# Order of the vector engine's per-slot work that carries the scan state from one chunk to the next

A Trainium2 kernel in raw Bass, reviewed for correctness before it was run.

## The reference

~~~python
import numpy as np
import jax
import jax.numpy as jnp
def _softmax(x, axis=-1):
    return jax.nn.softmax(x, axis=axis)
def _gelu(x):
    return jax.nn.gelu(x, approximate=True)
def _silu(x):
    return jax.nn.silu(x)
def _sigmoid(x):
    return jax.nn.sigmoid(x)
def _layernorm(x, axis=-1, eps=1e-05):
    m = jnp.mean(x, axis=axis, keepdims=True)
    v = jnp.var(x, axis=axis, keepdims=True)
    return (x - m) / jnp.sqrt(v + eps)
def _scatter_add(tgt, idx, src, axis=0):
    return tgt.at[idx].add(src)
def _segment_sum(src, seg, n):
    return jax.ops.segment_sum(src, seg, n)
kernel_name = 'mk_seq_preln_d1_jaxref_r4_6215c9'
def setup_inputs(seed: int=0):
    np.random.seed(seed)
    _w = jnp.asarray
    def _L0_attn_setup():
        import jax, jax.numpy as jnp
        import numpy as np
        D_MODEL, D_STATE, D_CONV, EXPAND = (256, 16, 4, 2)
        D_INNER = EXPAND * D_MODEL
        BATCH, SEQ = (2, 512)
        def _forward(x, in_proj_w, conv_w, conv_b, dt_w, dt_b, A_log, D, B_w, C_w, out_w):
            xz = x @ in_proj_w.T
            xc, z = jnp.split(xz, 2, axis=-1)
            h = jnp.transpose(xc, (0, 2, 1))
            h = jnp.pad(h, ((0, 0), (0, 0), (D_CONV - 1, 0)))
            h = jax.lax.conv_general_dilated(h, conv_w, (1,), 'VALID', dimension_numbers=('NCH', 'OIH', 'NCH'))
            h = h + conv_b[None, :, None]
            u = jnp.transpose(h, (0, 2, 1))
            dt = jnp.clip(jax.nn.sigmoid(u @ dt_w.T + dt_b), 0.0001, 1.0)
            A = -jnp.exp(A_log)
            Bm = u @ B_w.T
            Cm = u @ C_w.T
            u_t = jnp.transpose(u, (1, 0, 2))
            dt_t = jnp.transpose(dt, (1, 0, 2))
            B_t = jnp.transpose(Bm, (1, 0, 2))
            C_t = jnp.transpose(Cm, (1, 0, 2))
            def step(state, inp):
                ut, dtt, bt, ct = inp
                dA = jnp.exp(jnp.clip(dtt[:, :, None] * A, -5.0, 5.0))
                dB = dtt[:, :, None] * bt[:, None, :] * ut[:, :, None]
                state = dA * state + dB + 1e-06
                y = jnp.sum(state * ct[:, None, :], axis=-1) + D * ut
                return (state, y)
            state0 = jnp.zeros((x.shape[0], D_INNER, D_STATE), x.dtype)
            _, ys = jax.lax.scan(step, state0, (u_t, dt_t, B_t, C_t))
            y = jnp.transpose(ys, (1, 0, 2))
            y = y * jax.nn.silu(z)
            return y @ out_w.T
        key = jax.random.key(seed)
        ks = jax.random.split(key, 10)
        inv = lambda n: 1.0 / np.sqrt(n)
        return {'x': jax.random.normal(ks[0], (BATCH, SEQ, D_MODEL), jnp.float32), 'in_proj_w': jax.random.uniform(ks[1], (2 * D_INNER, D_MODEL), jnp.float32, -inv(D_MODEL), inv(D_MODEL)), 'conv_w': jax.random.uniform(ks[2], (D_INNER, D_INNER, D_CONV), jnp.float32, -inv(D_INNER * D_CONV), inv(D_INNER * D_CONV)), 'conv_b': jax.random.uniform(ks[3], (D_INNER,), jnp.float32, -inv(D_INNER * D_CONV), inv(D_INNER * D_CONV)), 'dt_w': jax.random.uniform(ks[4], (D_INNER, D_INNER), jnp.float32, -inv(D_INNER), inv(D_INNER)), 'dt_b': jax.random.uniform(ks[5], (D_INNER,), jnp.float32, -inv(D_INNER), inv(D_INNER)), 'A_log': jax.random.normal(ks[6], (D_INNER, D_STATE), jnp.float32) * 0.01, 'D': jnp.ones((D_INNER,), jnp.float32), 'B_w': jax.random.uniform(ks[7], (D_STATE, D_INNER), jnp.float32, -inv(D_INNER), inv(D_INNER)), 'C_w': jax.random.uniform(ks[8], (D_STATE, D_INNER), jnp.float32, -inv(D_INNER), inv(D_INNER)), 'out_w': jax.random.uniform(ks[9], (D_MODEL, D_INNER), jnp.float32, -inv(D_INNER), inv(D_INNER))}
    _L0_attn_in = _L0_attn_setup()
    def _L0_ffn_setup():
        import jax, jax.numpy as jnp
        import numpy as np
        B, S, H = (2, 1024, 256)
        E, K, I = (8, 2, 352)
        key = jax.random.key(seed)
        ks = jax.random.split(key, 9)
        sc = 0.02
        return {'hidden_states': jax.random.normal(ks[0], (B, S, H), jnp.float32), 'gate_w': jax.random.normal(ks[1], (E, H), jnp.float32) * sc, 'w_gate': jax.random.normal(ks[2], (E, H, I), jnp.float32) * sc, 'w_up': jax.random.normal(ks[3], (E, H, I), jnp.float32) * sc, 'w_down': jax.random.normal(ks[4], (E, I, H), jnp.float32) * sc, 'sw_gate': jax.random.normal(ks[5], (H, I), jnp.float32) * sc, 'sw_up': jax.random.normal(ks[6], (H, I), jnp.float32) * sc, 'sw_down': jax.random.normal(ks[7], (I, H), jnp.float32) * sc, 'shared_gate_w': jax.random.normal(ks[8], (1, H), jnp.float32) * sc}
    _L0_ffn_in = _L0_ffn_setup()
    _d = {'L0_attn_x': _L0_attn_in['x'], 'L0_attn_in_proj_w': _L0_attn_in['in_proj_w'], 'L0_attn_conv_w': _L0_attn_in['conv_w'], 'L0_attn_conv_b': _L0_attn_in['conv_b'], 'L0_attn_dt_w': _L0_attn_in['dt_w'], 'L0_attn_dt_b': _L0_attn_in['dt_b'], 'L0_attn_A_log': _L0_attn_in['A_log'], 'L0_attn_D': _L0_attn_in['D'], 'L0_attn_B_w': _L0_attn_in['B_w'], 'L0_attn_C_w': _L0_attn_in['C_w'], 'L0_attn_out_w': _L0_attn_in['out_w'], 'L0_ffn_gate_w': _L0_ffn_in['gate_w'], 'L0_ffn_w_gate': _L0_ffn_in['w_gate'], 'L0_ffn_w_up': _L0_ffn_in['w_up'], 'L0_ffn_w_down': _L0_ffn_in['w_down'], 'L0_ffn_sw_gate': _L0_ffn_in['sw_gate'], 'L0_ffn_sw_up': _L0_ffn_in['sw_up'], 'L0_ffn_sw_down': _L0_ffn_in['sw_down'], 'L0_ffn_shared_gate_w': _L0_ffn_in['shared_gate_w']}
    _x0 = _d['L0_attn_x']
    _d['L0_attn_x'] = jax.random.normal(jax.random.fold_in(jax.random.key(seed), 1), (8, 1024, 256), dtype=_x0.dtype)
    del _x0
    return _d
def reference(L0_attn_x, L0_attn_in_proj_w, L0_attn_conv_w, L0_attn_conv_b, L0_attn_dt_w, L0_attn_dt_b, L0_attn_A_log, L0_attn_D, L0_attn_B_w, L0_attn_C_w, L0_attn_out_w, L0_ffn_gate_w, L0_ffn_w_gate, L0_ffn_w_up, L0_ffn_w_down, L0_ffn_sw_gate, L0_ffn_sw_up, L0_ffn_sw_down, L0_ffn_shared_gate_w):
    def _L0_attn_ref(x, in_proj_w, conv_w, conv_b, dt_w, dt_b, A_log, D, B_w, C_w, out_w):
        import jax, jax.numpy as jnp
        import numpy as np
        D_MODEL, D_STATE, D_CONV, EXPAND = (256, 16, 4, 2)
        D_INNER = EXPAND * D_MODEL
        BATCH, SEQ = (2, 512)
        def _forward(x, in_proj_w, conv_w, conv_b, dt_w, dt_b, A_log, D, B_w, C_w, out_w):
            xz = x @ in_proj_w.T
            xc, z = jnp.split(xz, 2, axis=-1)
            h = jnp.transpose(xc, (0, 2, 1))
            h = jnp.pad(h, ((0, 0), (0, 0), (D_CONV - 1, 0)))
            h = jax.lax.conv_general_dilated(h, conv_w, (1,), 'VALID', dimension_numbers=('NCH', 'OIH', 'NCH'))
            h = h + conv_b[None, :, None]
            u = jnp.transpose(h, (0, 2, 1))
            dt = jnp.clip(jax.nn.sigmoid(u @ dt_w.T + dt_b), 0.0001, 1.0)
            A = -jnp.exp(A_log)
            Bm = u @ B_w.T
            Cm = u @ C_w.T
            u_t = jnp.transpose(u, (1, 0, 2))
            dt_t = jnp.transpose(dt, (1, 0, 2))
            B_t = jnp.transpose(Bm, (1, 0, 2))
            C_t = jnp.transpose(Cm, (1, 0, 2))
            def step(state, inp):
                ut, dtt, bt, ct = inp
                dA = jnp.exp(jnp.clip(dtt[:, :, None] * A, -5.0, 5.0))
                dB = dtt[:, :, None] * bt[:, None, :] * ut[:, :, None]
                state = dA * state + dB + 1e-06
                y = jnp.sum(state * ct[:, None, :], axis=-1) + D * ut
                return (state, y)
            state0 = jnp.zeros((x.shape[0], D_INNER, D_STATE), x.dtype)
            _, ys = jax.lax.scan(step, state0, (u_t, dt_t, B_t, C_t))
            y = jnp.transpose(ys, (1, 0, 2))
            y = y * jax.nn.silu(z)
            return y @ out_w.T
        return _forward(x, in_proj_w, conv_w, conv_b, dt_w, dt_b, A_log, D, B_w, C_w, out_w)
    def _L0_ffn_ref(hidden_states, gate_w, w_gate, w_up, w_down, sw_gate, sw_up, sw_down, shared_gate_w):
        import jax, jax.numpy as jnp
        import numpy as np
        B, S, H = (2, 1024, 256)
        E, K, I = (8, 2, 352)
        b, s, h = hidden_states.shape
        x = hidden_states.reshape(-1, h)
        logits = jnp.einsum('th,eh->te', x, gate_w)
        probs = jax.nn.softmax(logits.astype(jnp.float32), axis=-1)
        topk_w, topk_i = jax.lax.top_k(probs, K)
        topk_w = topk_w / jnp.sum(topk_w, axis=-1, keepdims=True)
        combine = jnp.sum(jax.nn.one_hot(topk_i, E, dtype=topk_w.dtype) * topk_w[..., None], axis=1)
        combine = combine.astype(x.dtype)
        g = jnp.einsum('th,ehi->eti', x, w_gate)
        u = jnp.einsum('th,ehi->eti', x, w_up)
        eo = jnp.einsum('eti,eih->eth', jax.nn.silu(g) * u, w_down)
        out = jnp.einsum('te,eth->th', combine, eo)
        sg = jax.nn.sigmoid(jnp.einsum('th,oh->to', x, shared_gate_w))
        so = jax.nn.silu(x @ sw_gate) * (x @ sw_up) @ sw_down
        out = out + sg * so
        return out.reshape(b, s, h)
    x = L0_attn_x
    x = x + _L0_attn_ref(_layernorm(x, axis=-1), L0_attn_in_proj_w, L0_attn_conv_w, L0_attn_conv_b, L0_attn_dt_w, L0_attn_dt_b, L0_attn_A_log, L0_attn_D, L0_attn_B_w, L0_attn_C_w, L0_attn_out_w)
    x = x + _L0_ffn_ref(_layernorm(x, axis=-1), L0_ffn_gate_w, L0_ffn_w_gate, L0_ffn_w_up, L0_ffn_w_down, L0_ffn_sw_gate, L0_ffn_sw_up, L0_ffn_sw_down, L0_ffn_shared_gate_w)
    return x
_drawn_inputs = setup_inputs
def setup_inputs(seed=0):
    import zlib
    import numpy as np
    out = dict(_drawn_inputs(seed))
    spreads = {'L0_attn_D': (1.0, 0.6)}
    factors = {'L0_attn_conv_b': 8.0,
     'L0_attn_dt_w': 8.0,
     'L0_attn_dt_b': 8.0,
     'L0_attn_A_log': 8.0,
     'L0_attn_B_w': 8.0,
     'L0_attn_C_w': 8.0,
     'L0_ffn_gate_w': 4.6,
     'L0_ffn_w_gate': 4.048,
     'L0_ffn_w_up': 4.013,
     'L0_ffn_w_down': 4.004,
     'L0_ffn_sw_gate': 5.691,
     'L0_ffn_sw_up': 5.641,
     'L0_ffn_sw_down': 5.638,
     'L0_ffn_shared_gate_w': 8.0}
    for name, (base, spread) in spreads.items():
        noise = np.random.default_rng([zlib.crc32(name.encode()), seed]).standard_normal(out[name].shape)
        drawn = base * np.exp(spread * noise) if base else spread * noise
        out[name] = jnp.asarray(drawn.astype(out[name].dtype))
    for name, factor in factors.items():
        out[name] = (out[name] * factor).astype(out[name].dtype)
    return out
~~~

## The kernel before

This version deadlocked:

~~~text
DeadlockException: Deadlock detected!
simulate(): machine quiescent with 46 timeline(s) still parked — deadlock:
  core 0 I-12249: parked on SemWait { wait: SyncWait { sync_type: semaphore, id: 145, ant_name: Some("half_ready"), wait_mode: sem_ge_imm, wait_value: Some(54), wait_reg: None }, receive_overhead_ns: 8 }
  core 0 I-14516: parked on SemWait { wait: SyncWait { sync_type: semaphore, id: 150, ant_name: Some("lead_ready"), wait_mode: sem_ge_imm, wait_value: Some(4), wait_reg: None }, receive_overhead_ns: 7 }
  core 0 I-14519: parked on DeviceAcquire { device: Engine { engine: DVE, component: WAIT_STAGE }, role: OTHER, parts: DeviceParts { mask: 65535, mode: 0 } }
  core 0 I-232: parked on SemWait { wait: SyncWait { sync_type: semaphore, id: 124, ant_name: Some("pool_product"), wait_mode: sem_ge_imm, wait_value: Some(13), wait_reg: None }, receive_overhead_ns: 0 }
  core 0 I-2674: parked on DeviceAcquire { device: Engine { engine: PE, component: WAIT_STAGE }, role: OTHER, parts: DeviceParts { mask: 65535, mode: 0 } }
  core 0 I-2674: parked on SemWait { wait: SyncWait { sync_type: semaphore, id: 155, ant_name: Some("o_free"), wait_mode: sem_ge_imm, wait_value: Some(7), wait_reg: None }, receive_overhead_ns: 29 }
  core 0 I-2675: parked on DeviceAcquire { device: Engine { engine: PE, component: WAIT_STAGE }, role: OTHER, parts: DeviceParts { mask: 65535, mode: 0 } }
[cut]
~~~

Parts that the change does not touch are left out, as marked.

~~~python
from contextlib import ExitStack
import concourse.bass as bass
from concourse import mybir
F32 = mybir.dt.float32
F32R = mybir.dt.float32r
I32 = mybir.dt.int32
U32 = mybir.dt.uint32
ALU = mybir.AluOpType
ACT = mybir.ActivationFunctionType
AX = mybir.AxisListType
BATCH, SEQ, DM = 8, 1024, 256
DI, NS, TAPS = 512, 16, 4
EXPERTS, HID = 8, 352
TOK = BATCH * SEQ
P = 128
TC = 256
CHUNKS = TOK // TC
PER_SEQ = SEQ // TC
NT = TC // P
KM = DM // P
KD = DI // P
FFNS = EXPERTS + 1
HB = 3
HROWS = [P, P, HID - 2 * P]
UNITS = HB
PICKS = 2
TILE = TC
CAP = TOK + TILE
TILES = TOK * PICKS // TILE + EXPERTS
XG_ROWS = EXPERTS * CAP + TILE
OUT_ROWS = TOK + TILE
HALO = TAPS - 1
NEAR = 4
PIECES = NS // NEAR
THRING = 2 * HB
VRING = 8
RING = 4
V_BANKS = 3
MUL_LEAD, DECAY_LEAD = 5, 3
PASSES = [(0, 0), (0, 1), (1, 0)]
BY_POOL = [0, 2, 4, 6, 8, 10, 12]
ROW = DM + 4
ID_COL, W_COL = DM, DM + 1
LN_EPS, STATE_EPS, DT_MIN, CLIP = 1e-5, 1e-6, 1e-4, 5.0
CLIP_EXP = 0.006737946999085467
EVACS, PROJ_USES, POST_USES = 4, 8, 6
HEAD = 1
class Chunk:
    def __init__(self, quad, pos):
        self.quad, self.pos = quad, pos
        self.par = pos % 2
        self.pair = quad * 2 + pos // 2
        self.index = quad * 4 + pos
    def plus(self, n):
        k = self.pos + n
        return Chunk(self.quad + k // 4, k % 4)
    def fixed(self):
# ... lines 58 to 61 left out
GU_SLOT, GATE_SLOT = [11, 12, 13], [12, 13, 14]
MIX_SLOT = 1
CONV_SLOT, Z_SLOT = [0, 1, 3, 4], [9, 10]
# ... lines 65 to 70 left out
def build(nc, x, wx, wconv, wz, wdt, wbc, wout, conv_b, dt_b, d_skip, a_log, wgate, wgu, wd, out):
    x_v = x.rearrange("(c k p) d -> c p k d", p=P, k=NT)
    out_v = out[0:TOK, :].rearrange("(c k p) d -> c p k d", p=P, k=NT)
    xg = nc.dram_tensor("x_by_expert", [XG_ROWS, ROW], F32, kind="Internal").ap()
    b_scratch = nc.dram_tensor("b_scratch", [2, 2 * NS, TC], F32, kind="Internal").ap()
    ctx = ExitStack()
    with ctx:
        def sb(name, shape, dt=F32):
            return ctx.enter_context(nc.sbuf_tensor(name, shape, dt))
        def sem(name):
            return ctx.enter_context(nc.semaphore(name))
# ... lines 82 to 185 left out
        banks = [ctx.enter_context(nc.psum_tensor(f"bank{i}", [P, 512], F32)) for i in range(8)]
# ... lines 187 to 276 left out
        RSTD_STEPS = 4
        NORM_STEPS = NT + NT - 1
        POST_STEPS = 1 + NT + (NT - 1) + (NT - 1) + NT + 2
        EARLY_LOADS, SMALL_LOADS = 7, 4
# ... lines 281 to 286 left out
        def kept(c, n):
            before_c = c.quad * 3 + min(c.pos, 3)
            return before_c * len(BY_POOL) + pool_products(n), (before_c * dve_products(NS) + dve_products(n)) * 2
        def carried(c):
            return c.quad * 3 + c.pos - 1
        def before(c, n, h):
            k = 2 * n + h
# ... lines 294 to 299 left out
        def run(body):
# ... lines 301 to 315 left out
            for pos in range(4):
                body.tile(Chunk(0, pos), False)
            with body.eng.Fori(1, TILES // 4 - 1) as i:
                for pos in range(4):
                    body.tile(Chunk(i, pos), False)
            for pos in range(4):
                body.tile(Chunk(TILES // 4 - 1, pos), pos == 3)
        def counted(t):
            return Chunk(t.quad + CHUNKS // 4, t.pos)
        def late_of(post):
            return None if not post or (post.fixed() and post.index == 0) else post.plus(-1)
        LAST = Chunk(0, 0).plus(CHUNKS - 1)
# ... lines 328 to 332 left out
        def _(sp):
# ... lines 334 to 368 left out
            class Body(Phases):
                eng = sp
                def start(self):
# ... lines 372 to 393 left out
                    for p in range(PIECES - 1):
                        load_c(Chunk(0, 0), p)
                def __call__(self, scan, post, proj, norm):
                    if norm:
                        load_x(norm)
# ... lines 399 to 404 left out
                    if scan:
                        load_res(scan)
                    if proj:
                        write_b(proj)
                        load_b(proj, 0)
                        load_b(proj, 1)
                        for p in range(PIECES - 1):
                            load_c(proj, p)
                def before_tiles(self):
                    store(LAST)
# ... lines 415 to 443 left out
        def _(pe):
# ... lines 445 to 597 left out
            class Body(Phases):
                eng = pe
                def start(self):
# ... lines 601 to 621 left out
                    proj_norm(Chunk(0, 1))
                def __call__(self, scan, post, proj, norm):
                    for slot in range(NS):
                        if slot == 0 and post:
# ... lines 626 to 642 left out
                        if post and slot == 10:
                            post_rank(post)
                        if proj:
                            project(proj, slot)
                        if norm and slot == 13:
                            proj_norm(norm)
# ... lines 649 to 672 left out
        def _(act):
# ... lines 674 to 681 left out
            def add_eps(c, n, h):
                act.wait_ge(v_mul, c.index * NS + n + 1)
                if c.pos:
                    act.wait_ge(lead_added, carried(c) * (NS // 2) + n // 2 + 1)
                c_, n_, h_ = before(c, n, h)
                if n_ in BY_POOL:
                    wait(act, half_ready, halves(c_, n_) + h_ + 1)
                elif not (c.fixed() and c.index == 0 and c_ is not c):
                    if c_.pos != 3:
                        act.wait_ge(dve_kept, kept(c_, n_)[1] + h_ + 1)
                    else:
# ... lines 693 to 708 left out
            def take_normed(c):
                act.wait_ge(pr_ready, c.index * PROJ_USES + 1)
                wait(act, xn_low, c.index)
                for part in xnT:
                    tail = part[:, :, TC:TC + HALO] if c.pos else halo_zero[:, :, :]
                    af(part[:, :, 0:HALO], tail, ACT.Copy).then_inc(halo_done, 1)
                act.wait_ge(halo_done, c.index * 2 + 2)
# ... lines 716 to 782 left out
            class Body(Phases):
                eng = act
                def start(self):
# ... lines 786 to 810 left out
                    take_normed(Chunk(0, 1))
                def __call__(self, scan, post, proj, norm):
                    def ahead(n):
                        return (None, 0) if not scan else (scan, n) if n < NS else (proj, n - NS)
                    for slot in range(NS):
                        c, n = ahead(slot + DECAY_LEAD)
# ... lines 817 to 821 left out
                        if post:
                            finish(post, slot)
                        if proj:
                            project(proj, slot)
                        if norm and slot == 4:
                            norm_apply(norm)
                        if proj and proj.pos and slot == 10:
                            first_decays(proj)
                        if post:
                            for u in units_of(slot, GATE_SLOT):
                                gate(post, u, False)
                        if norm and slot == 14:
                            take_normed(norm)
                        if scan and slot in BY_POOL and scan.pos != 3:
                            keep_last(scan, slot)
                        c, n = ahead(slot + 2)
# ... lines 838 to 855 left out
                def tile_out(self, t):
# ... lines 857 to 860 left out
                    for k in range(NT):
                        last = af(yt[t.par][:, k, :], dn_bank(True)[:, k * DM:(k + 1) * DM], ACT.Copy,
                                  scale=wts[t.pos][:, k:k + 1])
                    last.then_inc(yt_ready, 1)
                    act.wait_ge(yt_ready, t.index + 1)
# ... lines 866 to 868 left out
        def _(pool):
# ... lines 870 to 878 left out
            def c_times_state(c, n):
                pool.wait_ge(half_ready, halves(c, n + 1))
                if c.pos != 3:
                    pool.wait_ge(carry_done, kept(c, n + 1)[0])
                pool.wait_ge(c_loaded[n // NEAR], c.index * 16 + 16)
# ... lines 884 to 925 left out
            class Body(Phases):
                eng = pool
                def start(self):
# ... lines 929 to 969 left out
                    for n in range(MUL_LEAD):
                        b_times_dtu(Chunk(0, 0), n)
                def __call__(self, scan, post, proj, norm):
                    for slot in range(NS):
                        if scan and slot - 1 in BY_POOL:
# ... lines 975 to 985 left out
                        if scan and n < NS:
                            b_times_dtu(scan, n)
                        if scan and proj and n >= NS:
                            b_times_dtu(proj, n - NS)
                def before_tiles(self):
                    for i in range(2):
# ... lines 992 to 998 left out
                def send(self, t):
# ... lines 1000 to 1005 left out
                    for k in range(NT):
                        nc.gpsimd.indirect_dma_start(
                            out=out[:, :], out_offset=bass.IndirectOffsetOnAxis(
                                ap=ids[t.pos][:, k:k + 1], axis=0),
                            in_=yt[t.par][:, k, :], in_offset=None, compute_op=ALU.add).then_inc(sent[t.par], 16)
            run(Body())
        @block.vector
        def _(dve):
# ... lines 1014 to 1053 left out
            def scans(c, n, flag):
# ... lines 1055 to 1060 left out
                for h in range(2):
# ... lines 1062 to 1065 left out
                    vec_e.tensor_tensor_scan(s, decay, p, 0.0, ALU.mult, ALU.add).then_inc(half_ready, 1)
            def first_args(c):
                dve.wait_ge(dt_ready, c.index * NT + NT)
                wait(dve, lead_ready, carried(c) * PIECES)
                vec_e.tensor_tensor(out=first_da[:, :, :], in0=neg_a_by_state[:, :, :],
                                    in1=dt[c.par][:, :, 0].unsqueeze(1).to_broadcast([P, NS, KD]), op=ALU.mult) \
                    .then_inc(first_arg, 1)
            def add_lead(c, n):
                if n % NEAR == 0:
                    by_pool, by_dve = kept(c.plus(-1), n + NEAR)
                    dve.wait_ge(carry_done, by_pool)
                    dve.wait_ge(dve_kept, by_dve)
                    dve.wait_ge(first_da_ready, carried(c) + 1)
                    wait(dve, lead_added, carried(c) * (NS // 2))
                    vec_e.scalar_tensor_tensor(out=lead_in[:, n:n + NEAR, :], in0=first_da[:, n:n + NEAR, :],
                                               scalar=CLIP_EXP, in1=carry[:, n:n + NEAR, :], op0=ALU.max,
                                               op1=ALU.mult).then_inc(lead_ready, 1)
                    dve.wait_ge(lead_ready, carried(c) * PIECES + n // NEAR + 1)
                dve.wait_ge(v_mul, c.index * NS + n + 2)
                firsts = room[:, n % VRING:n % VRING + 2, :, 0]
                vec_e.tensor_tensor(out=firsts, in0=firsts, in1=lead_in[:, n:n + 2, :], op=ALU.add) \
                    .then_inc(lead_added, 1)
            def c_times_state(c, n):
                dve.wait_ge(c_loaded[n // NEAR], c.index * 16 + 16)
                row = c_all[n // NEAR][:, n % NEAR:n % NEAR + 1, :].to_broadcast([P, 2, TC])
                for h in range(2):
                    dve.wait_ge(half_ready, halves(c, n) + h + 1)
                    vec_e.tensor_tensor(out=v[n % VRING][:, 2 * h:2 * h + 2, :],
                                        in0=v_slot(n, h)[:, :].rearrange("p (j t) -> p j t", j=2), in1=row,
                                        op=ALU.mult).then_inc(dve_product, 1)
                    last = v_slot(n, h)[:, :].rearrange("p (j t) -> p j t", j=2)[:, :, TC - 1]
                    if c.pos != 3:
                        if c.pos:
                            dve.wait_ge(lead_ready, carried(c) * PIECES + n // NEAR + 1)
                        vec_e.tensor_copy(carry[:, n, 2 * h:2 * h + 2], last).then_inc(dve_kept, 1)
            def post_gate(c):
                dve.wait_ge(tr_ready, (c.index + 1) * NS)
                dve.wait_ge(zs_done, (c.index + 1) * NT)
                for k in range(NT):
                    vec_e.scalar_tensor_tensor(out=y_tok[:, k, :], in0=tr_bank[k][:, :], scalar=0.5,
                                               in1=zs[c.par][:, k, :], op0=ALU.mult, op1=ALU.mult) \
                        .then_inc(y_ready, 1)
            def finish(c, slot, step):
                if slot == 0:
                    post_gate(c)
                if slot == 4:
                    dve.wait_ge(o_ready, c.index * POST_USES + 3)
                    dve.wait_ge(res_loaded, c.index * 16 + 16)
                    r = x1[c.par][:, :, :].rearrange("p k d -> p (k d)")
                    step.did(vec_e.tensor_tensor(out=r, in0=o_bank[:, :], in1=r, op=ALU.add))
                    step.sync()
                    dve.sem_inc(o_free, 1)
                    stats(c, x1[c.par], o_st, o_mv, step, o_var_ready, o_rstd_ready)
                if slot == 9:
                    dve.wait_ge(o_ready, c.index * POST_USES + 5)
                    vec_e.tensor_copy(lg[:, :, :], o_bank[:, 0:NT * FFNS].rearrange("p (k e) -> p k e", k=NT)) \
                        .then_inc(lg_done, 1)
                    dve.wait_ge(lg_done, c.index + 1)
                    settle()
                    for k in range(NT - 1):
                        step.did(vec_e.max(top[:, k, :], lg[:, k, 0:EXPERTS]))
                    vec_e.max(top[:, NT - 1, :], lg[:, NT - 1, 0:EXPERTS]).then_inc(top_ready, 1)
                    dve.wait_ge(top_ready, c.index + 1)
                    settle()
                    for k in range(NT):
                        step.did(vec_e.max_index(top_i[:, k, :], top[:, k, :], lg[:, k, 0:EXPERTS]))
                    step.sync()
                    full = [P, PICKS, NT, EXPERTS]
                    vec_e.tensor_tensor(
                        out=hot[:, :, :, :],
                        in0=o_bank[:, NT * FFNS:NT * FFNS + EXPERTS].unsqueeze(1).unsqueeze(1).to_broadcast(full),
                        in1=top_i[:, :, 0:PICKS].rearrange("p k n -> p n k").unsqueeze(3).to_broadcast(full),
                        op=ALU.is_equal).then_inc(hot_ready, 1)
                    dve.wait_ge(hot_ready, c.index + 1)
                    dve.sem_inc(o_free, 1)
                if slot == 11:
                    dve.wait_ge(r_den_ready, c.index + 1)
                    step.did(vec_e.reciprocal(w_sh[c.par][:, :], r_den[:, 1, :]))
                    vec_e.reciprocal(xn2[c.par][:, :, W_COL], r_den[:, 0, :])
                    dve.wait_ge(o_ready, c.index * POST_USES + 6)
                    for n in range(PICKS):
                        last = vec_e.tensor_tensor(
                            out=picked[:, n, :, :],
                            in0=o_bank[:, 0:NT * EXPERTS].rearrange("p (k e) -> p k e", k=NT), in1=hot[:, n, :, :],
                            op=ALU.mult)
                    step.did(last)
                    vec_e.tensor_copy(base[:, :], o_bank[:, NT * EXPERTS:(NT + 1) * EXPERTS]).then_inc(o_free, 1)
                    step.sync()
                    vec_e.tensor_reduce(dest_f[:, :], picked[:, :, :, :].rearrange("p n k e -> p (n k) e"), AX.X,
                                        ALU.add).then_inc(dest_f_ready, 1)
                    assert step.k == POST_STEPS, step.k
            def gated(c, u, tiled):
                rows = HROWS[u]
                dve.wait_ge(th_ready, c.index * UNITS + u + 1)
                h = hid[0:rows, hid_slot(c, u), :]
                vec_e.scalar_tensor_tensor(out=h, in0=h, scalar=1.0, in1=gu_bank(c, u, tiled)[0:rows, 0:TC],
                                           op0=ALU.add, op1=ALU.mult).then_inc(hg_ready, 1)
                dve.wait_ge(hg_ready, c.index * UNITS + u + 1)
                vec_e.tensor_tensor(out=h, in0=h, in1=gu_bank(c, u, tiled)[0:rows, TC:2 * TC], op=ALU.mult) \
                    .then_inc(h_ready, 1)
            def mix(c):
                dve.wait_ge(dn_ready, c.index + 2 + HEAD)
                for k in range(NT):
                    r = x1[c.par][:, k, :]
                    last = vec_e.scalar_tensor_tensor(out=r, in0=dn_bank(False)[:, k * DM:(k + 1) * DM],
                                                      scalar=w_sh[c.par][:, k:k + 1], in1=r, op0=ALU.mult,
                                                      op1=ALU.add)
                last.then_inc(mix_done, 1)
            def tile_table():
                done = [0]
                def did(ins):
                    done[0] += 1
                    ins.then_inc(table_step, 1)
                    dve.wait_ge(table_step, done[0])
                full = [P, TILES, EXPERTS]
                did(vec_e.tensor_copy(tab_zero[:, :], base[:, :]))
                did(vec_e.tensor_tensor(out=n_tok[:, :], in0=base[:, :], in1=first_row[:, :], op=ALU.subtract))
                did(vec_e.tensor_scalar_mul(t_row[:, :], step_f[:, :], float(TILE)))
                did(vec_e.tensor_tensor(
                    out=n_gt[:, :, :], in0=n_tok[:, :].unsqueeze(2).to_broadcast([P, EXPERTS, TOK // TILE]),
                    in1=t_row[:, 0:TOK // TILE].unsqueeze(1).to_broadcast([P, EXPERTS, TOK // TILE]), op=ALU.is_gt))
                did(vec_e.tensor_reduce(n_tiles[:, :], n_gt[:, :, :], AX.X, ALU.add))
                did(vec_e.tensor_tensor_scan(n_incl[:, :], ones[:, 0:EXPERTS], n_tiles[:, :], 0.0, ALU.mult, ALU.add))
                did(vec_e.tensor_tensor(out=past[:, :, :], in0=n_incl[:, :].unsqueeze(1).to_broadcast(full),
                                        in1=step_f[:, :].unsqueeze(2).to_broadcast(full), op=ALU.is_le))
                did(vec_e.tensor_reduce(t_exp[:, :], past[:, :, :], AX.X, ALU.add))
                did(vec_e.tensor_tensor(out=past_t[:, :, :], in0=past[:, :, :],
                                        in1=n_tiles[:, :].unsqueeze(1).to_broadcast(full), op=ALU.mult))
                did(vec_e.tensor_reduce(t_used[:, :], past_t[:, :, :], AX.X, ALU.add))
                did(vec_e.tensor_tensor(out=t_row[:, :], in0=step_f[:, :], in1=t_used[:, :], op=ALU.subtract))
                did(vec_e.tensor_scalar_mul(t_row[:, :], t_row[:, :], float(TILE)))
                did(vec_e.tensor_scalar_mul(t_used[:, :], t_exp[:, :], float(CAP)))
                did(vec_e.tensor_tensor(out=t_row[:, :], in0=t_row[:, :], in1=t_used[:, :], op=ALU.add))
                did(vec_e.tensor_copy(tab[:, 0, :], t_exp[:, :]))
                did(vec_e.tensor_scalar_min(t_row[:, :], t_row[:, :], float(EXPERTS * CAP)))
                vec_e.tensor_copy(tab[:, 1, :], t_row[:, :]).then_inc(tab_ready, 1)
            class Body(Phases):
                eng = dve
                def start(self):
                    dve.sem_inc(h_ready, 1 + HEAD)
                    dve.sem_inc(o_free, HEAD)
                    dve.sem_inc(mix_done, HEAD)
                    dve.wait_ge(w_small, 16 * SMALL_LOADS)
                    dve.wait_ge(pool_const, 11)
                    for b in range(KD):
                        last = vec_e.tensor_scalar(out=diag_d[:, b, :], in0=ident[:, :], scalar1=vec[:, 2, b:b + 1],
                                                   scalar2=None, op0=ALU.mult)
                    last.then_inc(dve_const, 1)
                    vec_e.tensor_copy(step_f[:, :], step_i[:, :])
                    vec_e.tensor_copy(token_f[:, :], token_i[:, :])
                    vec_e.tensor_copy(iota_f[:, :], iota_i[:, :]).then_inc(dve_const, 1)
                    dve.wait_ge(dve_const, 2)
                    vec_e.tensor_scalar_mul(first_row[:, :], iota_f[:, :], float(CAP))
                    vec_e.tensor_scalar_mul(base[:, :], iota_f[:, :], float(CAP))
                    dve.wait_ge(a_exp_done, 1)
                    vec_e.tensor_scalar_mul(half_b[:, :], vec[:, 1, :], 0.5)
                    vec_e.tensor_scalar_mul(neg_a_by_state[:, :, :], a_exp[:, :, :].rearrange("p b n -> p n b"), -0.5)
                    vec_e.tensor_scalar_mul(neg_a[:, :, :], a_exp[:, :, :], -0.5).then_inc(dve_const, 1)
                    vec_e.reduce_max(a_max[:, 0:1], a_exp[:, :, :].rearrange("p b n -> p (b n)"), AX.X) \
                        .then_inc(dve_const, 1)
                    norm_stats(Chunk(0, 0))
                    for n in range(TAPS * KM):
                        if n == TAPS * KM - 1:
                            low_normed(Chunk(0, 0))
                            dve.wait_ge(w_early, 16 * EARLY_LOADS)
                            vec_e.tensor_scalar_mul(w_bc[:, :, 0:NS], w_bc[:, :, 0:NS], 0.5)
                        dve.wait_ge(comp_done, n + 1)
                        vec_e.tensor_tensor(out=w_conv[1][:, n // KM, n % KM, :], in0=banks[n][:, :],
                                            in1=w_conv[0][:, n // KM, n % KM, :], op=ALU.subtract) \
                            .then_inc(low_done, 1)
                    dve.wait_ge(comp_done, TAPS * KM + 1)
                    vec_e.tensor_tensor(out=w_z[1][:, :, :], in0=raw_z, in1=w_z[0][:, :, :], op=ALU.subtract) \
                        .then_inc(low_done, 1)
                    norm_stats(Chunk(0, 1))
                    dve.wait_ge(a_max_done, 1)
                    vec_e.tensor_scalar(out=a_flag[:, :], in0=a_max[:, 1:2], scalar1=CLIP, scalar2=None,
                                        op0=ALU.is_gt).then_inc(dve_const, 1)
                    dve.wait_ge(dve_const, 5)
                    self.flag = dve.value_load(a_flag[0:1, 0:1], min_val=0, max_val=1)
                    dve.wait_ge(evac, 3)
                    for h in range(2):
                        proj_dt(Chunk(0, 0), h)
                        dve.wait_ge(dt_ready, h + 1)
                        last = vec_e.tensor_tensor(out=dtu[:, 2 * h:2 * h + 2, :], in0=dt[0][:, 2 * h:2 * h + 2, :],
                                                   in1=uT[0][:, 2 * h:2 * h + 2, :], op=ALU.mult)
                    last.then_inc(dtu_ready, 1)
                    proj_gate(Chunk(0, 0), 0)
                    proj_gate(Chunk(0, 0), 1)
                    dve.wait_ge(da_zeroed, 1)
                    low_normed(Chunk(0, 1))
                def __call__(self, scan, post, proj, norm):
                    step = Steps(post_step, POST_STEPS, post) if post else None
                    for slot in range(NS):
                        if scan:
                            scans(scan, slot, self.flag)
                        if scan and slot not in BY_POOL:
                            c_times_state(scan, slot)
                        if post:
                            finish(post, slot, step)
                        if proj and slot in (8, 9):
                            proj_dt(proj, slot - 8)
                        if proj and proj.pos and slot == 9:
                            first_args(proj)
                        if scan and slot % 2:
                            c, n = (scan, slot + 3) if slot + 3 < NS else (proj, slot + 3 - NS)
                            if c and c.pos:
                                add_lead(c, n)
                        if proj and slot == 11:
                            proj_gate(proj, 0)
                            proj_gate(proj, 1)
                        if norm and slot == 15:
                            low_normed(norm)
                        if norm and slot == 2:
                            norm_stats(norm)
                        if post:
                            for u in units_of(slot, GATE_SLOT):
                                gated(post, u, False)
                            if slot == MIX_SLOT and late_of(post):
                                mix(late_of(post))
                def before_tiles(self):
                    mix(LAST)
                    tile_table()
                def tile(self, t, last):
                    gated(counted(t), 0, True)
                    gated(counted(t), 1, True)
                    dve.wait_ge(xt_loaded[t.par], t.pair * 16 + 16)
                    if not (t.fixed() and t.quad == 0):
                        dve.wait_ge(sent[t.par], (t.pair - 1) * NT * 16)
                    vec_e.tensor_copy(ids[t.pos][:, :], xt[t.par][:, :, ID_COL].bitcast(U32))
                    vec_e.tensor_copy(wts[t.pos][:, :], xt[t.par][:, :, W_COL]).then_inc(ids_ready, 1)
                    gated(counted(t), 2, True)
            assert PER_SEQ == 4
            run(Body())
def kernel(**inputs):
    import numpy as np
    import concourse.bacc as bacc
    from concourse import mybir as _mybir
    from concourse.bass_utils import run_bass_kernel_spmd
    g = {k: np.asarray(v) for k, v in inputs.items()}
    cont = np.ascontiguousarray
    def rows(a):
        return cont(a.reshape(-1, P, a.shape[1]).transpose(1, 0, 2))
    def cols(a):
        return cont(np.moveaxis(a.reshape(-1, P, *a.shape[1:]), 0, 1))
    in_w = g["L0_attn_in_proj_w"]
    gu = np.concatenate([np.concatenate([g["L0_ffn_w_gate"], g["L0_ffn_w_up"]], axis=2),
                         np.concatenate([g["L0_ffn_sw_gate"], g["L0_ffn_sw_up"]], axis=1)[None]], axis=0)
    dn = np.concatenate([g["L0_ffn_w_down"], g["L0_ffn_sw_down"][None]], axis=0)
    dn = np.concatenate([dn, np.zeros((FFNS, HB * P - HID, DM), dn.dtype)], axis=1)
    arrays = {
        "x": cont(g["L0_attn_x"].reshape(TOK, DM)),
        "wx": rows(in_w[0:DI]),
        "wconv": cont(g["L0_attn_conv_w"].transpose(1, 2, 0).reshape(KD, P, TAPS, DI).transpose(1, 0, 2, 3)),
        "wz": rows(in_w[DI:2 * DI].T),
        "wdt": rows(g["L0_attn_dt_w"].T),
        "wbc": rows(np.concatenate([g["L0_attn_B_w"], g["L0_attn_C_w"]], axis=0).T),
        "wout": rows(g["L0_attn_out_w"].T),
        "conv_b": cols(g["L0_attn_conv_b"]),
        "dt_b": cols(g["L0_attn_dt_b"]),
        "d_skip": cols(g["L0_attn_D"]),
        "a_log": cols(g["L0_attn_A_log"]),
        "wgate": rows(np.concatenate([g["L0_ffn_gate_w"], g["L0_ffn_shared_gate_w"]], axis=0).T),
        "wgu": cont(gu.reshape(FFNS, KM, P, 2 * HID).transpose(0, 2, 1, 3)),
        "wd": cont(dn.reshape(FFNS, HB, P, DM).transpose(0, 2, 1, 3)),
    }
    nc = bacc.Bacc("TRN2", target_bir_lowering=False, num_devices=1)
    args = [nc.dram_tensor(f"in_{k}", a.shape, _mybir.dt.from_np(a.dtype), kind="ExternalInput").ap()
            for k, a in arrays.items()]
    out = nc.dram_tensor("out_0", (OUT_ROWS, DM), F32, kind="ExternalOutput").ap()
    build(nc, *args, out)
    r = run_bass_kernel_spmd(nc, [{f"in_{k}": a for k, a in arrays.items()}], core_ids=[0])
    return r.results[0]["out_0"][:TOK].reshape(BATCH, SEQ, DM)
~~~

## The change

The selective scan runs in chunks of 256 steps. Each chunk except those at position 0 adds first-step decay times the kept state to column 0 of its input, and the decays for the next chunk go into the single buffer `first_da`. The change issues `first_args(proj)` after the slot's `add_lead` instead of before it. The current chunk's last read of `first_da` then precedes the refill in the vector queue, and the refill's wait on `lead_ready` can be met.

~~~diff
--- before.py
+++ after.py
@@ -1263,14 +1263,14 @@
                         if post:
                             finish(post, slot, step)
                         if proj and slot in (8, 9):
                             proj_dt(proj, slot - 8)
-                        if proj and proj.pos and slot == 9:
-                            first_args(proj)
                         if scan and slot % 2:
                             c, n = (scan, slot + 3) if slot + 3 < NS else (proj, slot + 3 - NS)
                             if c and c.pos:
                                 add_lead(c, n)
+                        if proj and proj.pos and slot == 9:
+                            first_args(proj)
                         if proj and slot == 11:
                             proj_gate(proj, 0)
                             proj_gate(proj, 1)
                         if norm and slot == 15:
~~~

## The check

The check is the build for the chip, then a run in the instruction-level simulator with its race detector on. The run must end, and the outputs must be finite and agree with the reference within bounds. The ways it can end:

A. it passes
B. a data race: two accesses to the same memory (SBUF, PSUM or DRAM) that nothing orders, a PSUM bank conflict among them
C. a semaphore race: a wait that different increments can meet, or an increment or clear that is not ordered with a wait and can change what the wait sees
D. deadlock or hang: instructions wait on each other for ever, whether the build finds the cycle, the simulator stops, or the run times out
E. NaN or inf turns up in an output or on the way
F. wrong values: finite, but they differ from the reference by more than the check allows
G. a read of memory that was never written or still holds another tile's data, or an access out of bounds
H. the build refuses the kernel: no space, an operand or instruction that the hardware rules do not allow, or a check of the builder such as low-precision accumulation
I. the chip stops the program with an error

## The review, before the run

**The old hang.** `first_args(proj)` waits for `carried(c) * PIECES` on `lead_ready`. With `proj` = chunk 2, `carried` is 1 and the value is 4, which is the parked wait. The pieces of chunk 1 come from `add_lead` at n = 0 (slot 13 of the previous trip), then n = 4, 8 and 12 at slots 1, 5 and 9. The fourth increment was issued behind the wait, in the same slot of the same in-order queue. With the new order it is ahead of it.

**`lead_ready` over all trips.**
- `proj.pos` 1 in quad q needs 12q. Quads 0 to q-1 gave 3 chunks of 4 pieces each, the last at slot 9 of the trip before.
- `proj.pos` 2 needs 12q+4 and `proj.pos` 3 needs 12q+8. Each is completed by `add_lead(scan, 12)` just above.
- `proj.pos` 0 skips the call, and the final trip has no `proj`.

**Can `add_lead(scan, 12)` block at slot 9?**
- It needs `v_mul` at `c.index * NS + 14`, which is Pool's product 13, issued at Pool slot 8 because `MUL_LEAD` is 5. The parked wait for `half_ready` 54 fits Pool slot 11 of chunk 1 (n = 10), so Pool was already past this.
- `carry_done` and `dve_kept` refer to the whole previous chunk (7 and 18 for chunk 0), finished a trip earlier.
- `first_da_ready` was already met for n = 0.

**Can ScalarE close a new cycle?** `first_decays(proj)` at its slot 10 waits for vector slot 9. Vector slot 9 needs `add_eps` of n = 9, issued at ScalarE slots 7 and 8. Vector slots 10 and 11 need n = 10 and 11, issued at slots 8 to 10, ahead of `first_decays`. `add_eps(12)` follows `first_decays` and needs `lead_added` from vector slot 9. `add_lead(proj, 0)` at slot 13 needs `first_da_ready`, after ScalarE slot 10. Each of these edges points backwards in slots. SP's wait for `pool_product` 13 (c row piece 2) and PE's wait for `o_free` 7 are consistent with work downstream of the stalled vector queue.

**`first_da` reuse.** The last reader is the `scalar_tensor_tensor` at n = 12. It increments `lead_ready`, and the vector queue waits for that before writing again. The Trainium skill's VectorE page says program order alone does not make a same-engine read-after-write safe; this code waits explicitly in both directions. ScalarE's previous update is covered by the wait on `first_da_ready` inside `add_lead`.

**`dt` column 0.** `dt_ready` at `c.index * NT + NT` follows both `proj_dt` calls. The buffer is refilled two chunks later, after `first_da_ready` has been waited for.

**`lead_in`.** It is rewritten only after `lead_added` reaches `carried(c) * 8`. The last of those adds is n = 14 at slot 11, before slot 13.

**`carry`.** The vector copies wait for their `lead_ready` piece when `c.pos` is nonzero. At position 0, the vector queue has already waited for all pieces of the preceding position 3. ScalarE's copies follow `half_ready`, which comes after `add_eps`, `lead_added` and the lead read.

**Indices.** n is even in `add_lead`, so `n % VRING + 2` is at most 8. Both operands are `[P, 2, KD]`. `kept` counts three kept chunks per quad, 7 by ScalarE and 9 times 2 halves by the vector engine.

**Numerics.** `neg_a_by_state` carries -0.5, the same scaling as `neg_a`. `max` with `CLIP_EXP` is the clip at -5, and the upper clip cannot act because A is negative. The lead is added before the epsilon, as in the reference recurrence.

**Least trusted place.** In the old run the vector queue never got beyond slot 9 of the second trip. The later post steps, the position 3 branch of `add_eps` (its `else` is cut), the register-indexed quads and the expert tiles are not vouched for by that run. The visible counts hold there, but hidden waits could still be off. A stale carry or an unordered bank reuse would be the likeliest remaining fault.

A 0.71, B 0.07, C 0.02, D 0.09, E 0.01, F 0.07, G 0.01, H 0.01, I 0.01

Forecast: A

## The result

The version passed the check. It also gave the right result on a Trainium2 chip.

## Why

**The hang and its removal.** The two versions differ only in where `first_args(proj)` stands in the slot body, so the pair of runs decides this point.

Before, at slot 9, the code order on the vector queue was `first_args(proj)` first and `add_lead(scan, 12)` second. The first holds `wait(dve, lead_ready, carried(c) * PIECES)`. With scan = chunk 1 and `proj` = chunk 2, `carried` is 0 * 3 + 2 - 1 = 1, so the value is 4. That is the value in the parked line for `lead_ready`.

The pieces of chunk 1 are issued by `add_lead` at n = 0 (slot 13 of the trip before), 4 (slot 1), 8 (slot 5) and 12 (slot 9). Three stood ahead of the wait and the fourth behind it in the same queue, so it could never issue. The trip before escaped because `proj` was chunk 1, `carried` was 0 and the value was 0.

After the change `add_lead(scan, 12)` stands ahead of the wait. The count works in every quad: `proj.pos` 1, 2 and 3 need 12q, 12q + 4 and 12q + 8. Position 0 skips the call.

**Dropping the wait was no fix for the old order.** `first_da` is a single buffer. `add_lead` reads `in0=first_da[:, n:n + NEAR, :]`, and `first_args` overwrites all of it. Removing the wait and keeping the old order would also have let the queue run on. The n = 12 read would then have taken values of the next chunk. `dve.wait_ge(first_da_ready, carried(c) + 1)` would not have stopped this, since it had already been met at n = 0. That variant was not run. In the new order, for `proj.pos` 2 and 3, the wait repeats the count that `add_lead` at n = 12 has just waited for on the same queue, so it is a second guard there.

**The place in the slot matters.** Placed after `add_lead` at slot 5, the call would find three pieces of four and hang again; its earlier wait on `dt_ready` would also stand ahead of the `proj_dt` calls of slots 8 and 9. Placed after slot 12, it would come too late by the code: ScalarE issues `first_decays(proj)` at its slot 10, ahead of its work for n = 12 (`ahead(slot + 2)`), which the scan of slot 12 appears to need. Neither was run. Slot 9, after `add_lead`, has the four pieces and still precedes both.

**`lead_in` and `carry`.** The first piece of a chunk waits for `carried(c) * (NS // 2)` on `lead_added`, which covers all eight adds of the previous kept lead. The last of them, n = 14, is issued at slot 11, ahead of slot 13. At positions 1 and 2 a vector copy into `carry` waits for `lead_ready` of its own piece. At slot 13 that is the fourth piece, issued at slot 9. Waiting for one piece more there would have asked for a piece of the next chunk, issued later in the same slot.

**Numbers.** `max` with `CLIP_EXP` gives the lower clip. The upper one cannot act, because A is negative and dt positive. The check and the chip run agree with the reference.

**Not settled.** The bodies of `first_decays`, the helper `wait` and part of `scans` are left out, so their part rests on the pass. The parked `half_ready` line names no engine. Its value 54 fits Pool's product for n = 10 of chunk 1, but ScalarE's `keep_last` could wait for the same value. The passing run shows that the later quads and expert tiles ended correctly; it does not show how much slack their waits have.

## On a chip

Nothing shown says whether the simulator's race detector reports two dependent vector instructions that are ordered only by their place in the queue, and this matters on a chip: the Trainium skill's VectorE page reports stale same-engine reads on trn2 when no semaphore stands between them. In the code shown, `add_lead` and `first_args` do wait on semaphores for `lead_ready`, and this version also gave the right result on a Trainium2 chip. That a chip run repeats the same result under other timing rests on nothing shown.

## The review in hindsight

The forecast was right. The deciding step was the count of `lead_ready`: pieces at slots 13, 1, 5 and 9 against a wait for 4, with the fourth "issued behind the wait, in the same slot of the same in-order queue". The parked value confirms it.

The second useful step was asking whether the move closes a new cycle through ScalarE, since `first_decays(proj)` sits at slot 10 and the later `add_eps` calls follow it.

One step was looser than it reads. "so Pool was already past this" takes the parked `half_ready` line to be Pool's, though that line names no engine. The conclusion did not need it: a `MUL_LEAD` of 5 puts product 13 at Pool slot 8, though the line that sets n there is left out.

The "Least trusted place" was fairly named, because the old run had stopped in the second trip and could not vouch for the later quads. The passing run closed it.

## What to carry to other kernels

When a wait on an in-order queue is met by increments from the same queue, list those increments in code order and count how many stand ahead of the wait. A first trip can pass because the value is 0 there, so count the second trip as well. When such a hang is fixed by moving the call, keep the wait if it guards a single buffer. Then check that the new place still comes before whatever the other engines need from it.
